# A change to a kernel

A Trainium2 kernel in raw Bass. Each change is traced through the code before it is run; then its result is given, and at the end why.

## The inputs

From the reference program:

~~~python
kernel_name = 'mk_vit_tower_d1_tok_img256_a38d9d'
~~~

The reference program's inputs, by name, type and shape:

~~~text
x: float32 [2, 1, 4096, 256]
L0_tok_d_gamma_batched: float32 [4096, 4096]
L0_tok_Wq: float32 [256, 256]
L0_tok_bq: float32 [256]
L0_tok_Wk: float32 [256, 256]
L0_tok_bk: float32 [256]
L0_tok_Wv: float32 [256, 256]
L0_tok_bv: float32 [256]
L0_tok_Wo: float32 [256, 256]
L0_tok_bo: float32 [256]
L0_tok_prelu_a: float32 []
L0_attn_gamma: float32 [256]
L0_attn_beta: float32 [256]
L0_attn_Wq: float32 [256, 256]
L0_attn_Wk: float32 [256, 256]
L0_attn_Wv: float32 [256, 256]
L0_attn_Wg: float32 [256, 256]
L0_attn_bg: float32 [256]
L0_attn_Wo: float32 [256, 256]
L0_attn_bo: float32 [256]
L0_ffn_attention_mask: float32 [8, 1, 1, 4096]
L0_ffn_wr: float32 [256, 1]
L0_ffn_br: float32 [1]
L0_ffn_w1: float32 [256, 1024]
L0_ffn_b1: float32 [1024]
L0_ffn_w2: float32 [1024, 256]
L0_ffn_b2: float32 [256]
~~~

## The kernel

This version passes the check below. Parts that the changes do not touch are left out, as marked.

~~~python
from contextlib import ExitStack
import concourse.bass as bass
from concourse import mybir
P = 128
CH = 512
TPC = CH // P
GT = 2
RG = 4
RP = 4
EPS = 1e-5
HEADS = 8
F32 = mybir.dt.float32
# ... lines 13 to 20 left out
class Program:
    def __init__(self, nc, ctx, ins, out, batches, tokens, width, heads, hidden):
        self.nc, self.ctx, self.ins, self.out = nc, ctx, ins, out
        self.B, self.T, self.D, self.H, self.F = batches, tokens, width, heads, hidden
        self.KD = width // P
        self.NC = tokens // CH
        self.ST = tokens // P
        self.NG = self.ST // GT
        self.used = {}
    def stand_alone(self, eng):
        eng.sem_inc(self.sem("went_on"), 1)
    def sem(self, name):
        if name not in self.used:
            self.used[name] = self.ctx.enter_context(self.nc.semaphore(name))
        return self.used[name]
def early(c, n):
    return isinstance(c, int) and c < n
def past(eng, sem, n):
    if not early(n, 1):
        eng.wait_ge(sem, n)
def sb(nc, ctx, name, shape, dt=F32):
# ... lines 42 to 53 stand in the diff
        qk_loaded, vo_loaded, loaded, made, rows, prod, kept, hi_ok, lo_ok = (
            pr.sem("w_" + n) for n in ("qk_loaded", "vo_loaded", "loaded", "consts", "rows", "products", "kept",
                                       "hi", "lo"))
        n_loads = 3 * 2 + 1 + 4
        x_ld, x_hi_ok, x_lo_ok = pr.sem("xp_ld0"), pr.sem("xp_hi"), pr.sem("xp_lo")
        x32 = query_tiles(work, KD)[0]
        block = pr.block
        @block.sync
        def _(sp):
# ... lines 63 to 65 left out
            sp.dma_start(x32, ins["xT"][0, 0]).then_inc(x_ld, 16)
            with nc.allow_non_contiguous_dma(reason="bias columns, once"):
# ... lines 68 to 70 left out
                sp.dma_start(W["bo_col"][:, :], ins["tok_bo"].rearrange("(k p) -> p k", p=P)).then_inc(loaded, 16)
            sp.dma_start(W["gamma"][:, :], ins["attn_gamma"].partition_broadcast(P)).then_inc(loaded, 16)
            sp.dma_start(W["beta"][:, :], ins["attn_beta"].partition_broadcast(P)).then_inc(loaded, 16)
            sp.dma_start(W["attn_bo"][:, :], ins["attn_bo"].partition_broadcast(P)).then_inc(loaded, 16)
            sp.dma_start(W["prelu"][:, :], ins["tok_prelu_a"].partition_broadcast(P)).then_inc(loaded, 16)
        @block.gpsimd
        def _(pool):
            nc.gpsimd.memset(ident[:, :], 0.0).then_inc(made, 1)
            nc.gpsimd.memset(ones[:, :], 1.0).then_inc(made, 1)
            pool.wait_ge(made, 2)
            nc.gpsimd.affine_select(out=ident[:, :], in_=ident[:, :], compare_op=ALU.not_equal, fill=1.0,
                                    base=0, pattern=[[-1, P]], channel_multiplier=1).then_inc(made, 1)
        @block.vector
        def _(dve):
# ... lines 85 to 87 left out
            dve.wait_ge(hi_ok, 1)
            nc.vector.tensor_tensor(W["a_lo"][:, :, :], a_f[:, :, :], W["a_hi"][:, :, :].bitcast(F32),
                                    ALU.subtract).then_inc(lo_ok, 1)
            dve.wait_ge(x_hi_ok, 1)
            nc.vector.tensor_tensor(W["x_lo"][:, 0], x32, W["x_hi"][:, 0].bitcast(F32), ALU.subtract).then_inc(x_lo_ok, 1)
            dve.wait_ge(loaded, 16 * n_loads)
            dve.wait_ge(made, 3)
            for k in range(KD):
                nc.vector.tensor_scalar(bq_rows[:, k, :], ones[:, :], bq2[:, k, 0:1], None,
                                        ALU.mult).then_inc(rows, 1)
                nc.vector.tensor_scalar(bv_rows[:, k, :], ones[:, :], bv2[:, k, 0:1], None,
                                        ALU.mult).then_inc(rows, 1)
            dve.wait_ge(prod, KD + 1)
            nc.vector.tensor_copy(W["bk_col"][:, :], pb[:, 0:2 * KD:2]).then_inc(kept, 1)
            for j in range(KD):
                nc.vector.tensor_copy(vo_f[:, j, :], pv[j][:, 0:D + 2]).then_inc(kept, 1)
            nc.vector.tensor_copy(W["v_bias"][:, :], pr_[:, 0:D + 2]).then_inc(kept, 1)
            dve.wait_ge(hi_ok, 2)
            nc.vector.tensor_tensor(W["vo_lo"][:, :, :], vo_f[:, :, :], W["vo_hi"][:, :, :].bitcast(F32),
# ... lines 107 to 114 stand in the diff
            nc.scalar.activation(W["x_hi"][:, 0], x32, ACT.Copy).then_inc(x_hi_ok, 1)
            act.wait_ge(kept, 2 * KD + 1)
            nc.scalar.activation(W["vo_hi"][:, :, :], vo_f[:, :, :], ACT.Copy).then_inc(hi_ok, 1)
        @block.tensor
        def _(pe):
# ... lines 120 to 142 left out
            for k in range(KD):
                last = pe.matmul(pr_[:, D:D + 2], bq_rows[:, k, :], bk2[:, k, :], start=False,
                                 stop=k == KD - 1, skip_group_check=True)
            last.then_inc(prod, 1)
def gram_view(work, D):
# ... lines 148 to 159 stand in the diff
        d_col = sb(nc, ctx, "d_col", [P, ST])
        gate = sb(nc, ctx, "gate", [P, RG, GT, CH])
        p32 = work[:, 0:RP * CH].rearrange("p (i t) -> p i t", i=RP)
        h_sb = work[:, RP * CH:RP * CH + TPC * D].rearrange("p (j d) -> p j d", j=TPC)
        x32 = query_tiles(work, KD)
# ... lines 165 to 177 stand in the diff
        S, Y, TR = pr.banks[0:2], pr.banks[2:4], pr.banks[4:8]
# ... lines 179 to 192 stand in the diff
        w_lo = pr.sem("w_lo")
        block = pr.block
        END = pr.B * NC
# ... lines 196 to 218 left out
        def _(sp):
            def load_x(b, c, sem, h=0):
                sp.dma_start(x32[h], ins["xT"][b, c]).then_inc(sem, 16)
# ... lines 222 to 259 left out
            def load_mn(c, h, last):
                if early(c, 1):
                    sp.wait_ge(mul_done, END * ST - 2 * GT)
                elif early(c, 2):
                    sp.wait_ge(mul_done, END * ST)
                if last:
                    for _, *what in stores[0:2]:
                        store(END - 1, pr.B - 1, NC - 1, *what)
                    sp.wait_ge(st_mn, 16 * END)
                past(sp, g_lo_ok, c - 1)
                for s in range(2):
                    sp.dma_start(gate[:, 2 * h + s, :, :], scratch["mn"][s, c].rearrange("p j d -> p (j d)")).then_inc(
                        gate_ld[2 * h + s], 16)
            sp.wait_ge(st_mn, 16 * (END - 1))
            gram_chunks(sp, lambda c, h: load_mn(c, h, is_last(c)))
        @block.scalar
        def _(act):
            def split_x(half, tile, sem_ld, loads, sem_hi):
# ... lines 278 to 291 stand in the diff
                for m in range(KD):
                    nc.scalar.activation(mnT_sb[:, m, :], TR[2 + m][:, :], ACT.Copy).then_inc(mnT_ok, 1)
            for b in range(pr.B):
                def project(c, J, h):
                    if is_last(c):
                        split_x(0, 0, xm_ld, b * NC + 1, xm_hi)
                    else:
                        act.wait_ge(xp_ld[1 - h], (J + 1 - (1 - h)) * 8 + 16)
                        nc.scalar.activation(x_hi[:, 1 - h], x32[1 - h], ACT.Copy).then_inc(xp_hi, 1)
                    for m in range(KD):
                        past(act, k_lo_ok, J * 2 + m - 3)
                        act.wait_ge(kp, J * 2 + m + 1)
                        nc.scalar.activation(p32[:, 2 * h + m, :], KP[m][:, :], ACT.Identity,
                                             bias=W["bk_col"][:, m:m + 1]).then_inc(k_evac, 1)
                    for m in range(KD):
                        act.wait_ge(k_evac, J * 2 + m + 1)
                        nc.scalar.activation(kt_hi[:, m, bass.ds(c * CH, CH)], p32[:, 2 * h + m, :],
                                             ACT.Copy).then_inc(k_hi_ok, 1)
                    for j in range(TPC):
                        act.wait_ge(v_evac, J * TPC + j + 1)
                        nc.scalar.activation(v_hi[:, c * TPC + j, :], vf[:, j, 0:D], ACT.Copy).then_inc(v_hi_ok, 1)
                chunks(act, b, project)
                def attend(c, M, h):
                    for i in range(ST):
                        if i == 1 and not early(c, 1):
                            keep_y(M - 1)
                        act.wait_ge(mul_done, M * ST + i + 1)
                        past(act, ret_done, M * ST + i - 1)
# ... lines 320 to 330 stand in the diff
                            keep_y(M)
                chunks(act, b, attend)
            def gram(c, h):
                act.wait_ge(gate_ld[2 * h], END * (NG // RG) * 16 + (c - h) * 8 + 16)
                act.wait_ge(gate_ld[2 * h + 1], END * (NG // RG) * 16 + (c - h) * 8 + 16)
                past(act, g_done, c - 1)
# ... lines 337 to 344 stand in the diff
        @block.vector
        def _(dve):
            def split_x(half, sem_hi, sem_lo, J, tile=0):
# ... lines 348 to 364 stand in the diff
                        dve.wait_ge(neg_ok, Q * 2 + i + 1)
                        nc.vector.scalar_tensor_tensor(h_sb[:, 2 * i:2 * i + 2, :], TR[i][:, :], 0.0,
                                                       mn_sb[:, 2 * i:2 * i + 2, :], ALU.max, ALU.add).then_inc(h_ok, 1)
            def moments(Q, part):
                for j in (2 * part, 2 * part + 1):
                    dve.wait_ge(h_ok, Q * 2 + part + 1)
                    nc.vector.bn_stats(stats[:, j, :], h_sb[:, j, :]).then_inc(stats_ok, 1)
                for j in (2 * part, 2 * part + 1):
                    dve.wait_ge(stats_ok, Q * TPC + j + 1)
                    pr.stand_alone(dve)
                    nc.vector.bn_aggr(mv[:, j, :], stats[:, j, :]).then_inc(mv_ok, 1)
            def norm(Q, part):
                dve.wait_ge(rstd_ok, Q + 1)
# ... lines 378 to 386 stand in the diff
                        dve.wait_ge(k_hi_ok, J * 2 + m + 1)
                        nc.vector.tensor_tensor(kt_lo[:, m, bass.ds(c * CH, CH)], p32[:, 2 * h + m, :],
                                                kt_hi[:, m, bass.ds(c * CH, CH)].bitcast(F32),
                                                ALU.subtract).then_inc(k_lo_ok, 1)
                    if is_last(c):
                        split_x(1 - h, xm_hi, xm_lo, b * NC)
                    else:
                        split_x(1 - h, xp_hi, xp_lo, J + 1, 1 - h)
                    for j in range(TPC):
                        past(dve, v_lo_ok, J * TPC + j - 3)
                        dve.wait_ge(vp, J * TPC + j + 1)
                        nc.vector.tensor_tensor(vf[:, j, :], VP[j][:, 0:D + 2], W["v_bias"][:, :],
                                                ALU.add).then_inc(v_evac, 1)
# ... lines 400 to 405 left out
                def attend(c, M, h):
                    def low(i):
                        dve.wait_ge(hi_done, M * ST + i + 1)
                        nc.vector.tensor_tensor(p_lo[:, i % 2, :], p32[:, i % RP, :], p_hi[:, i % 2, :].bitcast(F32),
                                                ALU.subtract).then_inc(lo_done, 1)
                    for i in range(ST):
# ... lines 412 to 414 left out
                        dve.wait_ge(scores, M * ST + i + 1)
                        if j == 0:
                            dve.wait_ge(gate_ld[g % RG], (M * (NG // RG) + g // RG + 1) * 16)
                        past(dve, lo_done, M * ST + i - RP + 1)
                        nc.vector.scalar_tensor_tensor(p32[:, i % RP, :], S[i % 2][:, :], d_col[:, i:i + 1],
# ... lines 420 to 426 stand in the diff
                            split_x(1 - h, xm_hi, xm_lo, M + 1)
                        if not early(M, 1):
# ... lines 429 to 455 stand in the diff
            nc.gpsimd.memset(power[:, :], -0.5).then_inc(power_ok, 1)
            def scale(Q):
                pool.wait_ge(mv_ok, (Q + 1) * TPC)
                pr.stand_alone(pool)
                nc.gpsimd.tensor_scalar(spread[:, :], mv[:, :, 1], 1.0 + EPS, EPS * EPS, ALU.mult,
                                        ALU.add).then_inc(spread_ok, 1)
                pool.wait_ge(spread_ok, Q + 1)
                pool.wait_ge(power_ok, 1)
                nc.gpsimd.tensor_tensor(rstd[:, :], spread[:, :], power[:, :], ALU.pow).then_inc(rstd_ok, 1)
                pool.wait_ge(z_ok, (Q + 1) * TPC)
                for j in range(TPC):
                    nc.gpsimd.tensor_tensor(mn_sb[:, j, :], mn_sb[:, j, :], W["gamma"][:, :],
                                            ALU.mult).then_inc(scaled, 1)
                for j in range(TPC):
                    pool.wait_ge(scaled, Q * TPC + j + 1)
                    nc.gpsimd.tensor_tensor(mn_sb[:, j, :], mn_sb[:, j, :], W["beta"][:, :], ALU.add).then_inc(mn_ok, 1)
                for j in range(TPC):
                    nc.gpsimd.tensor_tensor(h_sb[:, j, :], h_sb[:, j, :], W["attn_bo"][:, :], ALU.add).then_inc(hb_ok, 1)
            for b in range(pr.B):
                def project(c, J, h):
                    for j in range(TPC):
# ... lines 477 to 480 left out
                        nc.gpsimd.tensor_tensor(v_lo[:, c * TPC + j, :], vf[:, j, 0:D],
                                                v_hi[:, c * TPC + j, :].bitcast(F32), ALU.subtract).then_inc(v_lo_ok, 1)
                chunks(pool, b, project)
                def attend(c, M, h):
                    if not early(M, 1):
                        scale(M - 1)
                chunks(pool, b, attend)
# ... lines 488 to 513 stand in the diff
                    for m in range(KD):
                        past(pe, k_evac, J * 2 + m - 1)
                        cols = slice(m * P, (m + 1) * P)
                        n = 0
                        for k in range(KD):
                            for w, x in split_products(W["a_hi"][:, k, cols], W["a_lo"][:, k, cols],
                                                       x_hi[:, h, k, :], x_lo[:, h, k, :]):
# ... lines 521 to 600 left out
def start_mix(pr, W2, heads_in, M, scratch, last_mnT):
    nc, ins, D, KD, END = pr.nc, pr.ins, pr.D, pr.KD, pr.B * pr.NC
    (ld, made, whi, wlo, m_ld, hi_ok, lo_ok, vv, gg) = (pr.sem(n) for n in (
        "hw_ld", "hw_made", "hw_hi", "hw_lo", "mx_m_ld", "mx_hi_ok", "mx_lo_ok", "mx_vv", "mx_gg"))
# ... lines 605 to 608 left out
        sp.wait_ge(pr.sem("ret_done"), END * pr.ST)
# ... lines 610 to 619 left out
        sp.wait_ge(pr.sem("mnT_ok"), END * 2)
# ... lines 621 to 625 left out
        pool.wait_ge(pr.sem("ret_done"), END * pr.ST)
# ... lines 627 to 652 left out
        pe.wait_ge(pr.sem("h_ok"), END * 2)
        pe.wait_ge(pr.sem("mnT_ok"), END * 2)
        values_and_gates(pr, pe, W2, M, 0, 0)
def values_and_gates(pr, pe, W2, M, h, j, gates_free=()):
    cols = slice(j * P, (j + 1) * P)
    vv, gg = pr.sem("mx_vv"), pr.sem("mx_gg")
    for w, bank, sem, b in (("v", M["V"][1], vv, 1), ("v", M["V"][0], vv, 0), ("g", M["GB"][0], gg, 0),
                            ("g", M["GB"][1], gg, 1)):
# ... lines 661 to 669 left out
def head_weights(pr, W2, heads_in, grams, banks):
    nc, D, KD, B = pr.nc, pr.D, pr.KD, pr.B
# ... lines 672 to 677 left out
    ld, made, kept, tp, prod_ok, col_ok, cols_sb, att_ok, step, exp_ok = (pr.sem(n) for n in (
# ... lines 679 to 733 left out
def mix(pr, W2, M, OP, ahead, late, scratch, base, router, mlp_raw, W3):
    nc, ins, D, KD, NC = pr.nc, pr.ins, pr.D, pr.KD, pr.NC
    with ExitStack() as ctx:
# ... lines 737 to 739 left out
        x_first = ahead.x_first = h_in[:, 0, 0]
# ... lines 741 to 801 left out
        def _(act):
            def split(c, h):
                act.wait_ge(m_ld, (c + 1) * 32)
                nc.scalar.activation(m_hi[:, h], m32[:, :, :, :], ACT.Copy).then_inc(hi_ok, 1)
            def norm(c, h, s):
                past(act, st_x[s][h], (c - h) * 8 + 1)
                act.wait_ge(sh_ok, c * 2 + s + 1)
                for j in range(TPC):
                    nc.scalar.activation(xn[:, h, s, j, :], base[:, s, c * TPC + j, :], ACT.Identity,
                                         bias=shift[:, s, j:j + 1], scale=rstd[:, s, j:j + 1]).then_inc(xn_ok[s], 1)
            def blend(c, j):
# ... lines 813 to 819 left out
                for s in range(2):
                    act.wait_ge(gg, n + s + 1)
                    nc.scalar.activation(g_sb[:, s, :], GB[s][:, :], ACT.Sigmoid,
                                         bias=W2["bg_col"][:, j:j + 1]).then_inc(g_ok, 1)
            def high(c, h, j):
                past(act, op, (c - 1) * 4)
                for s in range(2):
                    act.wait_ge(og_ok, c * 4 + 2 * j + s + 1)
                    nc.scalar.activation(og_hi[:, h, s, j, :], og32[:, s, :], ACT.Copy).then_inc(ogh_ok, 1)
            def step(c, h):
                if within(c):
                    blend(c, 0)
                if within(c, -1):
                    split(c + 1, 1 - h)
# ... lines 834 to 840 stand in the diff
                    norm(NC - 2, 0, 1)
                    act.wait_ge(ogl_ok, 4 * NC)
                    ahead.act_split_turned()
# ... lines 844 to 859 left out
        def _(dve):
            def mixed(c, j):
                for s in range(2):
# ... lines 863 to 865 left out
                    nc.vector.scalar_tensor_tensor(o32[:, s, :], V[0][:, :], W2["att"][:, s, 0, j:j + 1], t1[:, s, :],
                                                   ALU.mult, ALU.add).then_inc(o_ok, 1)
# ... lines 868 to 872 left out
            def moments(c, h, s):
                dve.wait_ge(h_ld[h], (c - h) * 16 + 32)
                past(dve, xn_ok[s], c * TPC)
                for i in range(2):
                    dve.wait_ge(op, c * 4 + 2 * s + i + 1)
                    nc.vector.tensor_tensor(base[:, s, bass.ds(c * TPC + 2 * i, 2), :], OP[s][i][:, :],
                                            h_in[:, h, s, 2 * i:2 * i + 2, :], ALU.add).then_inc(h2_ok, 1)
# ... lines 880 to 883 left out
                for j in range(TPC):
                    dve.wait_ge(st_ok, c * 8 + 4 * s + j + 1)
                    pr.stand_alone(dve)
                    nc.vector.bn_aggr(mv[:, s, j, :], stats[:, s, j, :]).then_inc(mv_ok, 1)
# ... lines 888 to 898 left out
            def step(c, h):
# ... lines 900 to 902 left out
                    low(c - 1, 1 - h, 1)
                if within(c):
                    mixed(c, 0)
# ... lines 906 to 912 stand in the diff
                if within(c, 1):
                    moments(c - 1, 1 - h, 0)
                if within(c):
                    low(c, h, 0)
                if isinstance(c, int) and c == NC:
                    ahead.dve_split_turned()
# ... lines 919 to 930 left out
        def _(pool):
# ... lines 932 to 934 left out
            made = pr.sem("mw_made")
            nc.gpsimd.memset(power[:, :, :], -0.5).then_inc(power_ok, 1)
            nc.gpsimd.memset(W3["ones"][:, :], 1.0).then_inc(made, 1)
            pool.wait_ge(made, 1)
            nc.gpsimd.affine_select(out=W3["before"][:, :], in_=W3["ones"][:, :], compare_op=ALU.is_gt, fill=0.0,
                                    base=0, pattern=[[1, P]], channel_multiplier=-1).then_inc(made, 1)
            nc.gpsimd.iota(W3["index"][:, :], pattern=[[1, PIV]], base=1, channel_multiplier=0).then_inc(made, 1)
# ... lines 942 to 982 left out
        def _(pe):
# ... lines 984 to 997 left out
            def step(c, h):
                if within(c) and not early(c, 1):
                    pe.wait_ge(lo_ok, c + 1)
                    past(pe, o_ok, c * 4)
# ... lines 1002 to 1005 left out
                    pe.wait_ge(o_ok, c * 4 + 2)
                    values_and_gates(pr, pe, W2, M, h, 1, (c * 4 + 1, c * 4 + 2))
                if within(c, 1):
# ... lines 1009 to 1044 stand in the diff
        act.wait_ge(self.turned, u + 1)
        for k in range(self.pr.KD):
            act.activation(self.x_hi[h][:, k, :], self.TR[k][:, :], ACT.Copy).then_inc(self.hi_ok, 1)
    def dve_split_turned(self, u=0, h=0):
        dve = self.pr.nc.vector
        for k in range(self.pr.KD):
            dve.wait_ge(self.hi_ok, u * self.pr.KD + k + 1)
            dve.tensor_tensor(self.x_lo[h][:, k, :], self.TR[k][:, :], self.x_hi[h][:, k, :].bitcast(F32),
                              ALU.subtract).then_inc(self.lo_ok, 1)
def mlp(pr, W2, W3, ahead, act_halves, scratch, base, router, work):
    nc, ins, D, KD, NC, ST, F, B = pr.nc, pr.ins, pr.D, pr.KD, pr.NC, pr.ST, pr.F, pr.B
# ... lines 1056 to 1062 stand in the diff
        out_sb = work[:, 0:2 * TPC * D].rearrange("p (h j d) -> p h j d", h=2, j=TPC)
        act32 = work[:, 2 * TPC * D:2 * TPC * D + 2 * CH].rearrange("p (i t) -> p i t", i=2)
        x32 = work[:, 3 * TPC * D:4 * TPC * D].rearrange("p (j d) -> p j d", j=TPC)
        a_hi, a_lo = act_halves
        y = sb(nc, ctx, "y", [P, B * ST, D])
        ahead.x_hi.append(sb(nc, ctx, "fx_hi1", [P, KD, CH], F32R))
        ahead.x_lo.append(sb(nc, ctx, "fx_lo1", [P, KD, CH], F32R))
# ... lines 1070 to 1073 left out
        equal_b, earlier_b = (sb(nc, ctx, n, [P, B, ST], BF16) for n in ("equal_b", "earlier_b"))
        pivots, counts = sb(nc, ctx, "pivots", [P, B, PIV]), sb(nc, ctx, "counts", [P, B * PIV], BF16)
        passed = sb(nc, ctx, "passed", [P, B, PIV, ST], BF16)
        found, digit, need = sb(nc, ctx, "found", [P, B]), sb(nc, ctx, "dig", [P, B]), sb(nc, ctx, "need", [P, B])
# ... lines 1078 to 1086 stand in the diff
        block = pr.block
        x_all = scratch["xn"].rearrange("b c p j d -> (b c) p j d")
        out_all = pr.out.rearrange("b (c j p) d -> (b c) p j d", p=P, j=TPC)
# ... lines 1090 to 1100 left out
        def last(u):
            return isinstance(u, int) and u == NU - 1
# ... lines 1103 to 1109 left out
        def _(sp):
            def load(u):
                sp.dma_start(x32, x_all[u]).then_inc(x_ld, 16)
            def store(k, h):
                sp.wait_ge(out_ok, (k + 1) * TPC)
                sp.dma_start(out_all[k], out_sb[:, h]).then_inc(st_out[h], 16)
            def store_last():
                for j in (0, 2):
                    sp.wait_ge(out_ok, (NU - 1) * TPC + j + 2)
# ... lines 1119 to 1125 stand in the diff
                    sp.wait_ge(pr.sem("mw_lo1"), 1)
                    load(1)
                    for s in range(2):
                        ahead.store_last(s)
                    for sem in st_x:
                        sp.wait_ge(sem, 8 * NC + 1)
                    sp.wait_ge(pr.sem("mx_w_kept"), NC + 1)
# ... lines 1133 to 1142 left out
        def _(pool):
            def step(u, h):
                pool.wait_ge(x_ld, (u + 1) * 16)
                x = ahead.x_first if early(u, 1) else x32
                nc.gpsimd.tensor_tensor(all_base[:, bass.ds(u * TPC, TPC), :], all_base[:, bass.ds(u * TPC, TPC), :],
                                        x, ALU.add).then_inc(base_ok, 1)
            chunks(pool, step)
        @block.scalar
        def _(act):
            def step(u, h):
                for j in range(FT):
                    act.wait_ge(h1, u * FT + j + 1)
                    past(act, al_ok, u * FT + j - 1)
                    nc.scalar.activation(act32[:, j % 2, :], HB[j % 2][:, :], ACT.Gelu_apprx_tanh,
                                         bias=W3["b1"][:, j:j + 1]).then_inc(gelu_ok, 1)
                    past(act, y_done, u * FT + j - 1)
                    act.wait_ge(gelu_ok, u * FT + j + 1)
# ... lines 1160 to 1167 stand in the diff
                            for sem in st_x:
                                act.wait_ge(sem, 8 * NC + 1)
                        ahead.act_split_turned(u + 1, 1 - h)
            chunks(act, step)
        @block.vector
        def _(dve):
            links = [0]
            def link(ins):
                links[0] += 1
                ins.then_inc(chain, 1)
                dve.wait_ge(chain, links[0])
# ... lines 1179 to 1233 left out
            def keep_y(u):
                dve.wait_ge(y_done, (u + 1) * FT)
                for i in range(2):
                    nc.vector.tensor_tensor(y[:, bass.ds(u * TPC + 2 * i, 2), :], YB[i][:, :], W3["b2"][:, :, :],
                                            ALU.add).then_inc(y_kept, 1)
            def give(k, h):
                past(dve, st_out[h], (k - h) * 8)
                dve.wait_ge(base_ok, k + 1)
                for j in range(TPC):
                    dve.wait_ge(y_kept, k * 2 + j // 2 + 1)
                    nc.vector.scalar_tensor_tensor(out_sb[:, h, j, :], y[:, k * TPC + j, :],
                                                   all_pick[:, bass.ds(k * TPC + j, 1)], all_base[:, k * TPC + j, :],
                                                   ALU.mult, ALU.add).then_inc(out_ok, 1)
            def step(u, h):
                for j in range(FT):
                    dve.wait_ge(ah_ok, u * FT + j + 1)
                    nc.vector.tensor_tensor(a_lo[:, j % 2, :], act32[:, j % 2, :], a_hi[:, j % 2, :].bitcast(F32),
                                            ALU.subtract).then_inc(al_ok, 1)
                    if j == 0 and not early(u, 1):
                        if early(u, 2):
                            dve.wait_ge(b2_ld, 32)
                        keep_y(u - 1)
                    if early(u, 1) and 1 <= j <= 4:
                        ahead.route_last(j - 1)
                    if early(u, 1) and j == 6:
                        dve.wait_ge(pr.sem("mx_w_kept"), NC + 1)
# ... lines 1260 to 1267 stand in the diff
                        for k, kh in given(u, h)[j // 5:j // 5 + 1]:
                            give(k, kh)
                    if early(u, SEARCH) and not early(u, 1):
# ... lines 1271 to 1286 left out
        def _(pe):
            def second(u, j):
                pe.wait_ge(al_ok, u * FT + j + 1)
# ... lines 1290 to 1301 left out
                mm.then_inc(y_done, 1)
            def step(u, h):
                pe.wait_ge(lo_ok, (u + 1) * KD)
                for j in range(FT):
# ... lines 1306 to 1308 left out
                    for k in range(KD):
                        for w, x in split_products(W3["w1_hi"][:, k, cols], W3["w1_lo"][:, k, cols],
                                                   ahead.x_hi[h][:, k, :], ahead.x_lo[h][:, k, :]):
                            n += 1
                            mm = pe.matmul(HB[j % 2][:, :], w, x, start=n == 1, stop=n == 3 * KD)
                    mm.then_inc(h1, 1)
                    if j >= LAG:
                        second(u, j - LAG)
                    elif j == 0 and not early(u, 1):
# ... lines 1318 to 1324 stand in the diff
                        pe.matmul(CB[:, 0:B * PIV], W3["ones"][:, :], counts[:, :], start=True, stop=True).then_inc(summed, 1)
                    if isinstance(u, int) and u == SEARCH and j == 1:
                        pe.wait_ge(counted, 2 * STEPS + 1)
                        flat = (equal_b[:, :, :].rearrange("p b t -> p (b t)"), earlier_b[:, :, :].rearrange("p b t -> p (b t)"))
                        pe.matmul(TIES[:, 0:B * ST], W3["before"][:, :], flat[0], start=True, stop=False, skip_group_check=True)
                        pe.matmul(TIES[:, 0:B * ST], W3["ones"][:, :], flat[1], start=False, stop=True, skip_group_check=True)
                        pe.matmul(TIES[:, 256:256 + B], W3["ones"][:, :], above_n[:, :], start=False, stop=True,
                                  skip_group_check=True).then_inc(summed, 1)
# ... lines 1333 to 1336 left out
def tokenizer_tables(pr, ctx):
    nc, KD, D = pr.nc, pr.KD, pr.D
    W = {n: sb(nc, ctx, n, [P, D]) for n in ("gamma", "beta", "attn_bo")}
    W["prelu"] = sb(nc, ctx, "prelu", [P, 1])
    W["bo_col"], W["bk_col"] = sb(nc, ctx, "bo_col", [P, KD]), sb(nc, ctx, "bk_col", [P, KD])
    W["kt"] = sb(nc, ctx, "kt", [P, 2, KD, pr.T], F32R)
    W["x_hi"], W["x_lo"] = (sb(nc, ctx, n, [P, 2, KD, CH], F32R) for n in ("x_hi", "x_lo"))
    W["v_bias"] = sb(nc, ctx, "v_bias", [P, D + 2])
    W["a_hi"], W["a_lo"] = (sb(nc, ctx, n, [P, KD, D], F32R) for n in ("a_hi", "a_lo"))
    W["vo_hi"], W["vo_lo"] = (sb(nc, ctx, n, [P, KD, D + 2], F32R) for n in ("vo_hi", "vo_lo"))
    return W
def build(nc, ins, out, batches, tokens, width, heads, hidden):
    KD, NC, FT = width // P, tokens // CH, hidden // P
    with ExitStack() as ctx:
        pr = Program(nc, ctx, ins, out, batches, tokens, width, heads, hidden)
        scratch = {n: nc.dram_tensor(f"scratch_{n}", (batches, NC, P) + s, F32, kind="Internal").ap() for n, s in (
# ... lines 1353 to 1374 stand in the diff
            W3[x] = halves[:, i * n:(i + 1) * n].rearrange("p (k n) -> p k n", k=KD if i < 2 else FT)
        M = {"m32": piece[:, :].rearrange("p (b k t) -> p b k t", b=2, k=KD),
# ... lines 1377 to 1387 stand in the diff
            W2["bg_col"], W2["att"] = sb(nc, phase, "bg_col", [P, KD]), sb(nc, phase, "att_w", [P, 2, 2, KD])
            for x in "vgo":
                W2[x + "_hi"], W2[x + "_lo"] = (sb(nc, phase, f"w{x}{n}", [P, KD, width], F32R) for n in ("_hi", "_lo"))
            with ExitStack() as heads_phase:
                heads_in = {n: sb(nc, heads_phase, f"hw_{n}", shape) for n, shape in (
                    [(x, [P, KD, width]) for x in "vgokq"] +
                    [("prod", [P, 4, KD, width]), ("same_head", [P, P]), ("ones", [P, 2]), ("cols", [P, 16]),
# ... lines 1395 to 1400 left out
def _layouts(inputs):
# ... lines 1402 to 1404 left out
    B, _, T, D = x.shape
# ... lines 1406 to 1420 left out
def kernel(**inputs):
    import concourse.bacc as bacc
    from concourse.bass_utils import run_bass_kernel_spmd
    arrays, (B, T, D, F) = _layouts(inputs)
    nc = bacc.Bacc("TRN2", target_bir_lowering=False, num_devices=1, dynamic_dma_scratch_size=1024)
    ins = {n: nc.dram_tensor(f"in_{n}", a.shape, mybir.dt.from_np(a.dtype), kind="ExternalInput").ap()
# ... lines 1427 to 1431 left out
~~~

## The check

Each version is built for the chip and then run in the instruction-level simulator with its race detector on. The run must end, and the outputs must be finite and agree with the reference within bounds. A version can fail by a data race, a semaphore race, a deadlock, NaN or inf, wrong values, a read of memory that it has not written, or a refusal by the build. The simulator fills memory that was never written with NaN and refuses most reads of bytes that still belong to an earlier tile.

## Change 1, to the kernel above

~~~diff
--- before.py
+++ after.py
@@ -42,12 +42,12 @@
     return ctx.enter_context(nc.sbuf_tensor(name, shape, dt))
 def ps(nc, ctx, name, shape=(P, CH), dt=F32):
     return ctx.enter_context(nc.psum_tensor(name, list(shape), dt))
-def setup_weights(pr, W, ident_r, work):
+def setup_weights(pr, W, ident, work):
     nc, ins, KD, D = pr.nc, pr.ins, pr.KD, pr.D
     with ExitStack() as ctx:
         wqT, wkT, wvT, wo = (sb(nc, ctx, n, [P, KD, D]) for n in ("wqT", "wkT", "wvT", "wo"))
         bq2, bk2, bv2 = (sb(nc, ctx, n, [P, KD, 2]) for n in ("bq2", "bk2", "bv2"))
-        ones, ident = sb(nc, ctx, "ones_setup", [P, P]), sb(nc, ctx, "ident", [P, P])
+        ones = sb(nc, ctx, "ones_setup", [P, P])
         bq_rows, bv_rows = (sb(nc, ctx, n, [P, KD, P]) for n in ("bq_rows", "bv_rows"))
         a_f, vo_f = sb(nc, ctx, "a_f", [P, KD, D]), sb(nc, ctx, "vo_f", [P, KD, D + 2])
         pa, pv, (pb, pr_) = pr.banks[0:2], pr.banks[2:4], pr.banks[4:6]
@@ -107,8 +107,6 @@
                                     ALU.subtract).then_inc(lo_ok, 1)
         @block.scalar
         def _(act):
-            act.wait_ge(made, 3)
-            nc.scalar.activation(ident_r[:, :], ident[:, :], ACT.Copy).then_inc(made, 1)
             act.wait_ge(kept, KD)
             nc.scalar.activation(W["a_hi"][:, :, :], a_f[:, :, :], ACT.Copy).then_inc(hi_ok, 1)
             act.wait_ge(x_ld, 16)
@@ -148,12 +146,12 @@
     return work[:, 0:4 * 2 * D].rearrange("p (i n) -> p i n", i=4)
 def query_tiles(work, KD):
     return [work[:, (RP + i * KD) * CH:(RP + (i + 1) * KD) * CH].rearrange("p (k t) -> p k t", k=KD) for i in (1, 0)]
-def tokenizer(pr, W, ident_r, scratch, work):
+def tokenizer(pr, W, ident, scratch, work):
     nc, ins, D, KD, NC, ST, NG = pr.nc, pr.ins, pr.D, pr.KD, pr.NC, pr.ST, pr.NG
     assert KD == 2 and NG % RG == 0 and NC % 2 == 0 and pr.B == 2 and RG * GT * CH == 2 * 2 * TPC * D
     PAIRS = NC // 2
     TURN_Y, RECTIFY, MOMENTS, NORM, SPLIT_X = 4, 5, 7, 10, 12
-    MN_HI, MN_LO, TURN_MN, KEEP_MN = (max(n, ST * m // 16) for n, m in ((13, 7), (14, 8), (15, 10), (15, 12)))
+    TURN_MN, KEEP_MN = (max(n, ST * m // 16) for n, m in ((15, 10), (15, 12)))
     with ExitStack() as ctx:
         kt_hi, kt_lo = W["kt"][:, 0], W["kt"][:, 1]
         v_hi, v_lo = (sb(nc, ctx, n, [P, ST, D], F32R) for n in ("v_hi", "v_lo"))
@@ -165,13 +163,11 @@
         x_hi, x_lo = W["x_hi"], W["x_lo"]
         p_hi, p_lo = (sb(nc, ctx, n, [P, 2, CH], F32R) for n in ("p_hi", "p_lo"))
         vf = sb(nc, ctx, "vf", [P, TPC, D + 2])
-        turn_hi, turn_lo = (sb(nc, ctx, n, [P, TPC * D], F32R) for n in ("turn_hi", "turn_lo"))
+        yT = sb(nc, ctx, "yT", [P, KD, CH])
         mn_sb = sb(nc, ctx, "mn_sb", [P, TPC, D])
         mnT_sb = sb(nc, ctx, "mnT_sb", [P, KD, CH])
         stats, mv = sb(nc, ctx, "stats", [P, TPC, 6]), sb(nc, ctx, "mv", [P, TPC, 2])
         spread, rstd, power = (sb(nc, ctx, n, [P, TPC]) for n in ("spread", "rstd", "power"))
-        yT_hi, yT_lo = (t[:, :].rearrange("p (m t) -> p m t", m=KD) for t in (turn_hi, turn_lo))
-        mn_hi, mn_lo = (t[:, :].rearrange("p (j d) -> p j d", j=TPC) for t in (turn_hi, turn_lo))
         g32 = gate[:, :, :, :].rearrange("p (h b) g t -> p h b (g t)", h=2)
         g_hi, g_lo = (W["kt"][:, :, :, :].rearrange("p i k t -> p (i k t)")[:, i * 4 * TPC * D:(i + 1) * 4 * TPC * D]
                       .rearrange("p (h b n) -> p h b n", h=2, b=2) for i in range(2))
@@ -179,14 +175,14 @@
         KP, VP, G = S, [Y[0], Y[1], TR[0], TR[1]], [S[0], S[1], Y[0], Y[1]]
         pr.last_mnT = mnT_sb[:, :, :]
         (xp_hi, xp_lo, kp, k_evac, k_hi_ok, k_lo_ok, vp, v_evac, v_hi_ok, v_lo_ok, d_ok,
-         xm_ld, xm_hi, xm_lo, scores, mul_done, hi_done, lo_done, ret_done, y_hi_ok, y_evac,
+         xm_ld, xm_hi, xm_lo, scores, mul_done, hi_done, lo_done, ret_done, y_evac,
          y_turned, neg_ok, h_ok, stats_ok, mv_ok, spread_ok, rstd_ok, z_ok, scaled, mn_ok, hb_ok,
-         mn_hi_ok, mn_lo_ok, mn_turned, mnT_ok, st_h, st_mn, st_mnT, power_ok, g_hi_ok, g_lo_ok,
+         mn_turned, mnT_ok, st_h, st_mn, st_mnT, power_ok, g_hi_ok, g_lo_ok,
          g_done) = (pr.sem(n) for n in (
             "xp_hi", "xp_lo", "kp", "k_evac", "k_hi_ok", "k_lo_ok", "vp", "v_evac", "v_hi_ok",
             "v_lo_ok", "d_ok", "xm_ld", "xm_hi", "xm_lo", "scores", "mul_done", "hi_done", "lo_done",
-            "ret_done", "y_hi_ok", "y_evac", "y_turned", "neg_ok", "h_ok", "stats_ok", "mv_ok", "spread_ok",
-            "rstd_ok", "z_ok", "scaled", "mn_ok", "hb_ok", "mn_hi_ok", "mn_lo_ok", "mn_turned", "mnT_ok",
+            "ret_done", "y_evac", "y_turned", "neg_ok", "h_ok", "stats_ok", "mv_ok", "spread_ok",
+            "rstd_ok", "z_ok", "scaled", "mn_ok", "hb_ok", "mn_turned", "mnT_ok",
             "st_h", "st_mn", "st_mnT", "power_ok", "g_hi_ok", "g_lo_ok", "g_done"))
         gate_ld = [pr.sem(f"gate_ld{r}") for r in range(RG)]
         xp_ld = [pr.sem(f"xp_ld{h}") for h in range(2)]
@@ -278,14 +274,11 @@
                 act.wait_ge(sem_ld, loads * 16)
                 nc.scalar.activation(x_hi[:, half], x32[tile], ACT.Copy).then_inc(sem_hi, 1)
             def keep_y(Q):
+                past(act, y_turned, Q)
                 act.wait_ge(ret_done, (Q + 1) * ST)
                 for m in range(KD):
-                    nc.scalar.activation(yT_hi[:, m, :], Y[m][:, :], ACT.Identity,
-                                         bias=W["bo_col"][:, m:m + 1]).then_inc(y_hi_ok, 1)
-            def split_mn(Q):
-                act.wait_ge(mn_ok, (Q + 1) * TPC)
-                act.wait_ge(y_turned, Q + 1)
-                nc.scalar.activation(mn_hi, mn_sb[:, :, :], ACT.Copy).then_inc(mn_hi_ok, 1)
+                    nc.scalar.activation(yT[:, m, :], Y[m][:, :], ACT.Identity,
+                                         bias=W["bo_col"][:, m:m + 1]).then_inc(y_evac, 1)
             def keep_mnT(Q):
                 past(act, st_mnT, Q * 16)
                 act.wait_ge(mn_turned, Q + 1)
@@ -320,11 +313,8 @@
                         nc.scalar.activation(p_hi[:, i % 2, :], p32[:, i % RP, :], ACT.Copy).then_inc(hi_done, 1)
                         if i == SPLIT_X and not is_last(c):
                             split_x(1 - h, 0, xm_ld, M + 2, xm_hi)
-                        if not early(M, 1):
-                            if i == MN_HI:
-                                split_mn(M - 1)
-                            if i == KEEP_MN:
-                                keep_mnT(M - 1)
+                        if i == KEEP_MN and not early(M, 1):
+                            keep_mnT(M - 1)
                     if is_last(c):
                         if b < pr.B - 1:
                             split_x(0, 0, xp_ld[0], (b + 1) * PAIRS + 1, xp_hi)
@@ -337,8 +327,6 @@
                 nc.scalar.activation(g_hi[:, h], g32[:, h], ACT.Copy).then_inc(g_hi_ok, 1)
                 if early(c, 1):
                     keep_y(END - 1)
-                if isinstance(c, int) and c == NC - 2:
-                    split_mn(END - 1)
                 if is_last(c):
                     keep_mnT(END - 1)
             gram_chunks(act, gram)
@@ -348,17 +336,13 @@
                 dve.wait_ge(sem_hi, J + 1)
                 nc.vector.tensor_tensor(x_lo[:, half], x32[tile], x_hi[:, half].bitcast(F32),
                                         ALU.subtract).then_inc(sem_lo, 1)
-            def keep_y(Q):
-                for m in range(KD):
-                    dve.wait_ge(y_hi_ok, Q * 2 + m + 1)
-                    nc.vector.scalar_tensor_tensor(yT_lo[:, m, :], Y[m][:, :], W["bo_col"][:, m:m + 1],
-                                                   yT_hi[:, m, :].bitcast(F32), ALU.add, ALU.subtract).then_inc(y_evac, 1)
             def rectify(Q, part):
                 for i in range(2):
                     if part == 0:
                         dve.wait_ge(y_turned, Q + 1)
                         past(dve, st_h, Q * 16)
                         past(dve, st_mn, Q * 16)
+                        past(dve, mn_turned, Q)
                         nc.vector.tensor_scalar(mn_sb[:, 2 * i:2 * i + 2, :], TR[i][:, :], 0.0, W["prelu"][:, 0:1],
                                                 ALU.min, ALU.mult).then_inc(neg_ok, 1)
                     else:
@@ -378,9 +362,6 @@
                 for j in (2 * part, 2 * part + 1):
                     nc.vector.tensor_scalar(mn_sb[:, j, :], h_sb[:, j, :], mv[:, j, 0:1], rstd[:, j:j + 1],
                                             ALU.subtract, ALU.mult).then_inc(z_ok, 1)
-            def split_mn(Q):
-                dve.wait_ge(mn_hi_ok, Q + 1)
-                nc.vector.tensor_tensor(mn_lo, mn_sb[:, :, :], mn_hi.bitcast(F32), ALU.subtract).then_inc(mn_lo_ok, 1)
             for b in range(pr.B):
                 def project(c, J, h):
                     def low_k(m):
@@ -420,7 +401,6 @@
                                                        gate[:, g % RG, j, :], ALU.add, ALU.mult).then_inc(mul_done, 1)
                         if i == 0 and not early(c, 1):
                             low(0)
-                            keep_y(M - 1)
                         elif i > 1 or i == 1 and early(c, 1):
                             low(i - 1)
                         if i == SPLIT_X + 1 and not is_last(c):
@@ -429,27 +409,21 @@
                             for at, what in ((RECTIFY, rectify), (MOMENTS, moments), (NORM, norm)):
                                 if i in (at, at + 1):
                                     what(M - 1, i - at)
-                            if i == MN_LO:
-                                split_mn(M - 1)
                     low(ST - 1)
                     if is_last(c):
                         if b < pr.B - 1:
                             split_x(0, xp_hi, xp_lo, (b + 1) * NC)
-                            keep_y(M)
                 chunks(dve, b, attend)
             def gram(c, h):
                 dve.wait_ge(g_hi_ok, c + 1)
                 nc.vector.tensor_tensor(g_lo[:, h], g32[:, h], g_hi[:, h].bitcast(F32), ALU.subtract).then_inc(g_lo_ok, 1)
                 if early(c, 1):
-                    keep_y(END - 1)
                     for what in (rectify, moments):
                         for part in range(2):
                             what(END - 1, part)
                 elif early(c, 2):
                     for part in range(2):
                         norm(END - 1, part)
-                if isinstance(c, int) and c == NC - 2:
-                    split_mn(END - 1)
             gram_chunks(dve, gram)
         @block.gpsimd
         def _(pool):
@@ -488,26 +462,24 @@
             scale(END - 1)
         @block.tensor
         def _(pe):
-            def turn(out, hi, lo):
-                pe.matmul(out, hi, ident_r[:, :], start=True, stop=False)
-                return pe.matmul(out, lo, ident_r[:, :], start=False, stop=True)
             def turn_y(Q):
                 pe.wait_ge(y_evac, (Q + 1) * 2)
                 for j in range(TPC):
                     for m in range(KD):
                         t = slice(j * P, (j + 1) * P)
-                        last = turn(TR[j // 2][:, (j % 2) * D + m * P:(j % 2) * D + (m + 1) * P],
-                                    yT_hi[:, m, t], yT_lo[:, m, t])
+                        last = pe.transpose(TR[j // 2][:, (j % 2) * D + m * P:(j % 2) * D + (m + 1) * P],
+                                            yT[:, m, t], ident[:, :])
                 last.then_inc(y_turned, 1)
             def turn_mn(Q):
                 past(pe, mnT_ok, Q * 2)
-                pe.wait_ge(mn_lo_ok, Q + 1)
+                pe.wait_ge(mn_ok, (Q + 1) * TPC)
                 for m in range(KD):
                     for j in range(TPC):
                         d = slice(m * P, (m + 1) * P)
-                        last = turn(TR[2 + m][:, j * P:(j + 1) * P], mn_hi[:, j, d], mn_lo[:, j, d])
+                        last = pe.transpose(TR[2 + m][:, j * P:(j + 1) * P], mn_sb[:, j, d], ident[:, :])
                 last.then_inc(mn_turned, 1)
             pe.wait_ge(w_lo, 1)
+            pe.wait_ge(pr.sem("w_consts"), 3)
             for b in range(pr.B):
                 def project(c, J, h):
                     pe.wait_ge(xp_lo, J + 1)
@@ -834,7 +806,6 @@
                 if within(c):
                     high(c, h, 0)
                 if isinstance(c, int) and c == NC:
-                    ahead.act_split(x_first)
                     act.wait_ge(raw_ld, 48)
                     for x in ("w1", "w2"):
                         nc.scalar.activation(W3[x + "_hi"], mlp_raw[x], ACT.Copy).then_inc(pr.sem("mw_hi"), 1)
@@ -906,7 +877,6 @@
                 if within(c, 2) and within(c):
                     route(c - 2, h, 0)
                 if isinstance(c, int) and c == NC:
-                    ahead.dve_split(x_first)
                     dve.wait_ge(pr.sem("mw_hi"), 1)
                     nc.vector.tensor_tensor(W3["w1_lo"], mlp_raw["w1"], W3["w1_hi"].bitcast(F32),
                                             ALU.subtract).then_inc(pr.sem("mw_lo1"), 1)
@@ -1009,36 +979,23 @@
                     project(c - 1, 1 - h, 1)
             chunks(pe, step)
             pe.wait_ge(g_ok, 4 * NC)
-            ahead.pe_turn()
+            ahead.pe_turn(x_first)
 STEPS = 4
 PIV = 15
 SEARCH = 5
 class AheadOfMLP:
-    def __init__(self, pr, ident_r, s_hi, s_lo, x_hi, x_lo, TR):
-        self.pr, self.ident_r, self.s_hi, self.s_lo, self.TR = pr, ident_r, s_hi, s_lo, TR
+    def __init__(self, pr, ident, x_hi, x_lo, TR):
+        self.pr, self.ident, self.TR = pr, ident, TR
         self.x_hi, self.x_lo = [x_hi], [x_lo]
-        (self.x_ld, self.shi_ok, self.slo_ok, self.turned, self.hi_ok, self.lo_ok) = (pr.sem("ff_" + n) for n in (
-            "x_ld", "shi_ok", "slo_ok", "turned", "hi_ok", "lo_ok"))
-    def act_split(self, x32, u=0):
-        pr, act = self.pr, self.pr.nc.scalar
-        past(act, self.turned, u)
-        if early(u, 1):
-            act.wait_ge(pr.sem("mx_lo_ok"), pr.NC)
-        act.wait_ge(self.x_ld, (u + 1) * 16)
-        act.activation(self.s_hi, x32, ACT.Copy).then_inc(self.shi_ok, 1)
-    def dve_split(self, x32, u=0):
-        dve = self.pr.nc.vector
-        dve.wait_ge(self.shi_ok, u + 1)
-        dve.tensor_tensor(self.s_lo, x32, self.s_hi.bitcast(F32), ALU.subtract).then_inc(self.slo_ok, 1)
-    def pe_turn(self, u=0):
+        self.x_ld, self.turned, self.hi_ok, self.lo_ok = (pr.sem("ff_" + n) for n in (
+            "x_ld", "turned", "hi_ok", "lo_ok"))
+    def pe_turn(self, x32, u=0):
         pe, KD = self.pr.nc.tensor, self.pr.KD
         past(pe, self.lo_ok, u * KD)
-        pe.wait_ge(self.slo_ok, u + 1)
+        pe.wait_ge(self.x_ld, (u + 1) * 16)
         for k in range(KD):
             for j in range(TPC):
-                out, d = self.TR[k][:, j * P:(j + 1) * P], slice(k * P, (k + 1) * P)
-                pe.matmul(out, self.s_hi[:, j, d], self.ident_r[:, :], start=True, stop=False)
-                t = pe.matmul(out, self.s_lo[:, j, d], self.ident_r[:, :], start=False, stop=True)
+                t = pe.transpose(self.TR[k][:, j * P:(j + 1) * P], x32[:, j, k * P:(k + 1) * P], self.ident[:, :])
         t.then_inc(self.turned, 1)
     def act_split_turned(self, u=0, h=0):
         act = self.pr.nc.scalar
@@ -1056,7 +1013,7 @@
     FT, NU = F // P, B * NC
     K = max(1, int(0.5 * pr.T)) - 1
     LAG = 2
-    SPLIT, TURN, SPLIT_T = 1, 3, 4
+    TURN, SPLIT_T = 3, 4
     CATCH_UP = SEARCH - 2
     assert FT == 8 and SEARCH == STEPS + 1 and NU >= SEARCH + CATCH_UP + 2
     with ExitStack() as ctx:
@@ -1078,9 +1035,9 @@
         reach, zero = sb(nc, ctx, "reach", [P, B, PIV]), sb(nc, ctx, "zero", [P, ST])
         above_n = sb(nc, ctx, "above_n", [P, B], BF16)
         YB, CB, TIES, HB = pr.banks[0:2], pr.banks[2], pr.banks[3], pr.banks[4:6]
-        (x_ld, slo_ok, lo_ok, base_ok, h1, gelu_ok, ah_ok, al_ok, y_done, y_kept, chain, counted, summed, out_ok,
+        (x_ld, turned, lo_ok, base_ok, h1, gelu_ok, ah_ok, al_ok, y_done, y_kept, chain, counted, summed, out_ok,
          b2_ld) = (
-            pr.sem("ff_" + n) for n in ("x_ld", "slo_ok", "lo_ok", "base_ok", "h1", "gelu_ok", "ah_ok", "al_ok",
+            pr.sem("ff_" + n) for n in ("x_ld", "turned", "lo_ok", "base_ok", "h1", "gelu_ok", "ah_ok", "al_ok",
                                         "y_done", "y_kept", "chain", "counted", "summed", "out_ok", "b2_ld"))
         st_x = [pr.sem(f"mx_st_x{s}{h}") for s in range(2) for h in range(2)]
         st_out = [pr.sem(f"ff_st_out{h}") for h in range(2)]
@@ -1119,7 +1076,7 @@
                     sp.dma_start(out_all[NU - 1, :, j:j + 2], out_sb[:, 1, j:j + 2]).then_inc(st_out[1], 16)
             def step(u, h):
                 if not last(u) and not early(u, 1):
-                    sp.wait_ge(slo_ok, u + 1)
+                    sp.wait_ge(turned, u + 1)
                     sp.wait_ge(base_ok, u + 1)
                     load(u + 1)
                 if early(u, 1):
@@ -1160,8 +1117,6 @@
                     nc.scalar.activation(a_hi[:, j % 2, :], act32[:, j % 2, :], ACT.Copy).then_inc(ah_ok, 1)
                     if early(u, 1) and j < 2:
                         ahead.norm_last(j)
-                    if j == SPLIT and not last(u):
-                        ahead.act_split(x32, u + 1)
                     if j == SPLIT_T and not last(u):
                         if early(u, 1):
                             act.wait_ge(pr.sem("mx_w_kept"), NC + 1)
@@ -1260,8 +1215,6 @@
                         for sem in st_x:
                             dve.wait_ge(sem, 8 * NC + 1)
                         make_keys()
-                    if j == SPLIT and not last(u):
-                        ahead.dve_split(x32, u + 1)
                     if j == SPLIT_T and not last(u):
                         ahead.dve_split_turned(u + 1, 1 - h)
                     if j in (3, 6):
@@ -1318,7 +1271,7 @@
                         for back in range(LAG, 0, -1):
                             second(u - 1, FT - back)
                     if j == TURN and not last(u):
-                        ahead.pe_turn(u + 1)
+                        ahead.pe_turn(x32, u + 1)
                     if early(u, SEARCH) and not early(u, 1) and j % 4 == 3:
                         n = 2 * (u - 1) + j // 4
                         pe.wait_ge(counted, n + 1)
@@ -1353,22 +1306,21 @@
             ("h", (TPC, width)), ("mn", (TPC, width)), ("mnT", (KD, CH)), ("xn", (TPC, width)))}
         pr.block = ctx.enter_context(nc.Block())
         banks = pr.banks = [ps(nc, ctx, f"bank{i}") for i in range(8)]
-        ident_r = sb(nc, ctx, "ident_r", [P, P], F32R)
+        ident = sb(nc, ctx, "ident", [P, P])
         work = sb(nc, ctx, "work", [P, 2 * KD * hidden])
         with ExitStack() as phase:
             W = tokenizer_tables(pr, phase)
-            setup_weights(pr, W, ident_r, work)
-            tokenizer(pr, W, ident_r, scratch, work)
+            setup_weights(pr, W, ident, work)
+            tokenizer(pr, W, ident, scratch, work)
         base = sb(nc, ctx, "base", [P, batches, pr.ST, width])
         router = sb(nc, ctx, "router", [P, batches, pr.ST])
         W2 = {"wr": sb(nc, ctx, "wr", [P, width]), "br": sb(nc, ctx, "br", [P, 1])}
         W3 = {"b1": sb(nc, ctx, "b1", [P, FT]), "digit": sb(nc, ctx, "digit", [P, PIV])}
         W3["ones"], W3["before"] = sb(nc, ctx, "ones", [P, P], BF16), sb(nc, ctx, "before", [P, P], BF16)
         W3["index"] = sb(nc, ctx, "index", [P, PIV], I32)
-        places = [-(-nc.sbuf_base // 32) * 32]
         piece = sb(nc, ctx, "piece", [P, 2 * TPC * width])
         halves = sb(nc, ctx, "halves", [P, 4 * KD * hidden], F32R)
-        places.append(-(-nc.sbuf_base // 32) * 32)
+        late_at = -(-nc.sbuf_base // 32) * 32
         late = sb(nc, ctx, "late", [P, 8 * CH])
         n = KD * hidden
         for i, x in enumerate(("w1_hi", "w1_lo", "w2_hi", "w2_lo")):
@@ -1377,11 +1329,9 @@
              "V": banks[4:6], "GB": banks[6:8]}
         M["m_hi"], M["m_lo"] = (halves[:, i * 2 * n:(i + 1) * 2 * n].rearrange(
             "p (h b k t) -> p h b k t", h=2, b=2, k=KD) for i in range(2))
-        s_hi, s_lo = (nc.alloc_sbuf_tensor_at(n, [P, TPC, width], F32R, offset=places[0] + i * TPC * width * 4)[:, :, :]
-                      for i, n in enumerate(("xn_hi", "xn_lo")))
-        x_hi, x_lo, a_hi, a_lo = (nc.alloc_sbuf_tensor_at(n, [P, 2, CH], F32R, offset=places[1] + i * 2 * CH * 4)
+        x_hi, x_lo, a_hi, a_lo = (nc.alloc_sbuf_tensor_at(n, [P, 2, CH], F32R, offset=late_at + i * 2 * CH * 4)
                                   for i, n in enumerate(("fx_hi0", "fx_lo0", "act_hi", "act_lo")))
-        ahead = AheadOfMLP(pr, ident_r, s_hi, s_lo, x_hi, x_lo, banks[6:8])
+        ahead = AheadOfMLP(pr, ident, x_hi, x_lo, banks[6:8])
         mlp_raw = {"w2": work[:, 0:n].rearrange("p (k n) -> p k n", k=FT),
                    "w1": work[:, n:2 * n].rearrange("p (k n) -> p k n", k=KD)}
         with ExitStack() as phase:
~~~

### Trace

1. Hunks in order.
- setup_weights: takes `ident`; drops its local `ident`, the ACT copy to `ident_r`, and the fourth `made` increment.
- tokenizer buffers: `turn_hi/turn_lo` (4096 B each) become `yT` (4096 B). MN_HI and MN_LO go. Semaphores y_hi_ok, mn_hi_ok and mn_lo_ok go.
- ACT: `keep_y` writes `yT`, waits on y_turned and increments y_evac; `split_mn` goes.
- DVE: `keep_y` and `split_mn` go; `rectify` gains `past(dve, mn_turned, Q)`.
- PE: `turn_y` and `turn_mn` become fp32 transposes into TR; a w_consts wait is added.
- mix: `act_split(x_first)` and `dve_split(x_first)` go; `pe_turn()` becomes `pe_turn(x_first)`.
- AheadOfMLP: shi_ok and slo_ok go; `pe_turn` waits on x_ld itself.
- mlp: splits removed; SP waits `turned` in place of slo_ok.
- build: `ident` takes the place of `ident_r`; the `xn_hi/xn_lo` overlay on `piece` goes; `late_at` replaces `places[1]`.

2. Identity. Pool writes `ident` by memset (made 1), waits made 2, and affine_select brings made to 3. PE waits `pe.wait_ge(pr.sem("w_consts"), 3)` and "w_consts" is the name behind `made`. `ident` is now allocated in build's outer context, so it outlives both phases. Printed waits on `made` ask for at most 3. The PE lines of setup (120 to 142) are left out. Closed on what is printed.

3. Transpose legality. Input `yT[:, m, t]` is [128,128] fp32 SBUF, the identity is fp32 SBUF, the output is fp32 PSUM, 128 columns inside one bank. The Trainium skill's TensorE page describes the transpose as data against identity with output to PSUM, and the PSUM page says that transposes write the input dtype uncast. Four column blocks share each bank and nothing accumulates, so cleared bits harm nothing. Closed.

4. `yT`. Is the earlier transpose finished before ACT overwrites it? keep_y(0) skips the wait. keep_y(1) waits y_turned 1, set by turn_y(0) during tile 1; keep_y(1) runs at i = 1 of tile 2. At the batch boundary keep_y(NC-1) waits NC-1, which turn_y(NC-2) supplies in tile NC-1. The last, keep_y(END-1), waits END-1, met in the last attend tile. No cycle. y_evac still rises by 2 per tile, now from ACT's `then_inc(y_evac, 1)`.

5. TR[0:2]. y_evac used to come from DVE, behind rectify(Q-1). Does turn_y(Q) now race those DVE reads? ACT's `act.wait_ge(ret_done, (Q + 1) * ST)` needs PE's last product of tile Q, which needs low(ST-1) of tile Q. DVE issues that after rectify(Q-1), and the VectorE queue is strict FIFO. Ordering survives through ret_done. Closed.

6. `mn_sb`. The new PE reader is turn_mn(Q), after `pe.wait_ge(mn_ok, (Q + 1) * TPC)`; Pool's beta add is the last writer. The next writer is rectify(Q+1) part 0, behind `past(dve, mn_turned, Q)` evaluated at Q+1, which is turn_mn(Q) done. Tile 0 skips; rectify(END-1) waits END-1, produced in the last attend tile. TURN_MN and KEEP_MN keep their old values. Closed.

7. Space. The tokenizer phase shrinks by 4096 B, so no growth. `mn_sb` and `mnT_sb` move down. SP and PE in `start_mix` wait `mnT_ok` at END * 2, after turn_mn(END-1). The later phases' layout is partly left out; no printed overlap goes wrong.

8. Weights in `halves`. ACT's removed `mx_lo_ok` wait: does w1_hi overwrite live data? n = KD*hidden = 2048 floats; w1_hi lies at 0:n, which is m_hi with h = 0, and w2_hi at 2n:3n, which is m_lo with h = 0. Both belong to chunk NC-2. ACT's `act.wait_ge(gg, n + s + 1)` for chunk NC-1 already places PE past chunk NC-2. That wait is not needed here, and the overlay on `piece` that needed it is gone.

9. The other removed wait is `act.wait_ge(self.x_ld, (u + 1) * 16)` in act_split at u = 0. What did it order? Old chain: x_ld at 16 (x_first landed), then ACT's split, then ACT's w1_hi (`mw_hi`), then DVE's w1_lo (`mw_lo1`), then SP:
`sp.wait_ge(pr.sem("mw_lo1"), 1)` / `load(1)`.
load(1) is `sp.dma_start(x32, x_all[u]).then_inc(x_ld, 16)`, on the same semaphore. So load 0 had fully landed before load 1 was issued.

10. The new chain to load(1): ACT waits `raw_ld` 48 and writes w1_hi; DVE waits mw_hi 1 and gives mw_lo1; SP issues load(1). raw_ld counts other DMAs. x_ld appears nowhere in it. Could `turned` supply the order? For u = 0 the line `if not last(u) and not early(u, 1):` skips `sp.wait_ge(turned, u + 1)` and the base_ok wait. ACT's act_split_turned() follows the w1 and w2 copies, and DVE's dve_split_turned() follows w1_lo, so neither precedes mw_lo1. PE's x_ld wait in pe_turn comes after `pe.wait_ge(g_ok, 4 * NC)` and releases only `turned`.

11. Is issue order on SP enough? The Trainium skill's DMA page says completion is not FIFO per issuing engine, and that two DMAs in flight on one semaphore can fill each other's count. With load 0 partly landed at, say, 12 and load 1 contributing 4, x_ld reads 16. PE's `pe.wait_ge(self.x_ld, (u + 1) * 16)` at u = 0, and Pool's wait for 16 before reading `ahead.x_first`, can then pass early. Increments of two DMAs can meet one wait: a semaphore race, with a possible early read of x_first behind it.

12. Could SP wait elsewhere? SP's lines in mix, where x_first is loaded, are left out. The only relevant printed waits before load(1) are those above; `store_last`, the st_x waits and mx_w_kept all come after it.

13. Later trips. For u = 1, SP waits turned 2 and base_ok 2 before load(2); turned 2 needs PE's wait on x_ld 32, base_ok 2 needs Pool's. From then on one load is in flight at a time, and x32 is overwritten only after both readers. Closed; only the u = 0 to 1 handover is open.

14. `x_hi/x_lo` half 0 sit at `late_at`, the rounded base taken just before `late`, as before; ACT still waits ogl_ok 4*NC first.

15. Weighing. Tokenizer changes keep their orders, and operands and space are sound. The one order lost on the printed lines is between load 0 and load 1 on `ff_x_ld`, formerly carried by ACT's removed wait. A race detector would meet that as an ambiguous semaphore wait, whatever the actual timing. The remaining doubt is the unprinted SP code in mix. The forecast is a semaphore race.

Verdict before the run: it fails with a semaphore race (chance of passing: 30 in 100).

### Result

The version failed with a semaphore race.

~~~text
SemaphoreRace: PE (I-17103) waits for semaphore $156 ff_x_ld >= 16, which can be met by SP (I-14881) (incremented it to 16) and also by SP (I-17114) (incremented it to 32): on hardware the wait may pass after either.
~~~

## Trying a fix

Steps 9 to 11 found this fault: I-14881 is load 0 into `x_first`, I-17114 is `load(1)`, and I-17103 is the wait for 16 on `ff_x_ld` in `pe_turn`. One repair is to order `load(1)` behind load 0's 16; a wait on SP also covers Pool's wait.

~~~diff
--- before.py
+++ after.py
@@ -1082,4 +1082,5 @@
                 if early(u, 1):
                     sp.wait_ge(pr.sem("mw_lo1"), 1)
+                    sp.wait_ge(x_ld, 16)
                     load(1)
                     for s in range(2):
~~~

The increments to 32 now follow a wait for the full 16, so neither PE nor Pool can have its wait for 16 met by load 1. Load 0 is already issued by SP and needs nothing from `load(1)`, so no cycle arises, and no count or space changes. The remaining risk is a second fault behind this one: PE now reads `x_first` directly, `mn_sb` and `mnT_sb` have moved, and parts of the later layout are left out. Chance of passing: 85 in 100.

The patched version passed the check.

The run confirms that SP's wait for 16 before `load(1)` removes the semaphore race and that no second fault shows in the simulator; the patched version was not run on a chip. The patch cures the fault and takes back no part of the change. It gives up only the overlap of load 1 with load 0, which the version before the change did not have either. That I-14881 is load 0 into `x_first` rests on a left-out line of SP in mix, so it is likely rather than shown. No other printed place needs the same wait.

## Why change 1 failed

Before the change, ACT's wait for the first load in `act_split` stood ahead of the weight copies on which SP waits, so the second load was issued only after the first had landed. The rule comes from the message and from the Trainium skill's DMA page: two DMAs in flight on one semaphore can fill each other's count, and issue order on SP is not completion order.

By that page a chip could be harmed too: PE or Pool could read `x_first` before it has fully landed. How often is not measured; the weight work that SP waits for may make an overlap unlikely, but where load 0 is issued is not printed, and a likelihood is not an order.

The trace in hindsight. The forecast was right, and steps 9 to 11 decided it. Steps 4 and 6 rested on left-out PE lines that place `turn_y` and `turn_mn`, and step 8 on the left-out definition of `n` in blend. Step 12 left open SP's unprinted code in mix; the result settles that no wait there orders the loads. The patched version keeps every part of change 1, which settles for the check, not for a chip, the doubts on `yT`, `mn_sb`, the transposes and space.

To carry over. When a removed block held a wait on a DMA semaphore, follow everything that queued behind that wait to the next DMA that increments the same semaphore, and check the first trip, where loop guards may skip the replacement wait.
